# A change to a kernel

A Trainium2 kernel in Tile for eight cores. Each change is traced through the code before it is run; then its result is given, and at the end why.

## The inputs

From the reference program:

~~~python
kernel_name = 'mk_decoder_postln_d1_seqx_r8_076132'
~~~

The reference program's inputs, by name, type and shape, before any split over the cores:

~~~text
x: bfloat16 [16, 56, 256]
ctx_2048: bfloat16 [16, 1500, 256]
L0_attn_w_qkv: bfloat16 [768, 256]
L0_attn_w_out: bfloat16 [256, 256]
L0_attn_w_c1: bfloat16 [64, 256]
L0_attn_w_c2: bfloat16 [1, 64]
L0_xattn_wq: bfloat16 [256, 256]
L0_xattn_bq: bfloat16 [256]
L0_xattn_wkv: bfloat16 [512, 256]
L0_xattn_bkv: bfloat16 [512]
L0_xattn_wp: bfloat16 [256, 256]
L0_xattn_bp: bfloat16 [256]
L0_ffn_gate_w: bfloat16 [256, 8]
L0_ffn_gate_b: bfloat16 [8]
L0_ffn_w1: bfloat16 [8, 256, 1024]
L0_ffn_b1: bfloat16 [8, 1024]
L0_ffn_w2: bfloat16 [8, 1024, 256]
L0_ffn_b2: bfloat16 [8, 256]
~~~

## The kernel

This version passes the check below.

~~~python
import ml_dtypes
import numpy as np
from concourse import mybir
from concourse.kernels.custom_comms.mesh import tile_mesh_allgather_device
F32 = mybir.dt.float32
BF = mybir.dt.bfloat16
I32 = mybir.dt.int32
I8 = mybir.dt.int8
ALU = mybir.AluOpType
AF = mybir.ActivationFunctionType
AX = mybir.AxisListType
ET = mybir.EngineType
S, D, H, DH = 56, 256, 16, 16
M, MP = 1500, 1504
MT = 12
E, F = 8, 1024
NEG = -1e30
CORES = ("core_a", "core_b", "hbm")
def input_shard_spec():
    return {"x": (CORES, None, None), "ctx_2048": (CORES, None, None)}
def _tables():
    inv_freq = (1.0 / np.float32(10000.0) ** (np.arange(0, DH, 2, dtype=np.float32) / np.float32(DH))).astype(np.float32)
    fr = np.outer(np.arange(S, dtype=np.float32), inv_freq).astype(np.float32)
    emb = np.concatenate([fr, fr], axis=-1)
    cos, sin = np.cos(emb), np.sin(emb)
    sgn = np.where(np.arange(DH) % 2 == 0, -1.0, 1.0).astype(np.float32)
    cosT = np.tile(cos.T, (8, 1))
    sinT = np.tile((sin * sgn[None, :]).T, (8, 1))
    p = np.arange(128)
    hmask = (p[:, None] // DH == np.arange(8)[None, :]).astype(np.float32) * (DH ** -0.5)
    kb = np.zeros((128, 2), np.float32)
    kb[92:96, 0] = NEG
    kb[0:4, 1] = NEG
    swap = (p[:, None] == (p[None, :] + 64) % 128).astype(np.float32)
    f = np.concatenate([cosT, sinT, hmask, kb, swap, np.eye(128)], axis=1).astype(np.float32)
    k = p % 64
    q = np.arange(S)
    maskT = np.where((k[:, None] > q[None, :]) | (k[:, None] >= S), NEG, 0.0)
    maskA = np.where(q[None, :] > (p % S)[:, None], NEG, 0.0)
    b = np.concatenate([np.eye(128), maskT, maskA], axis=1).astype(ml_dtypes.bfloat16)
    return f, b
def kernel(tc, ins, outs):
    nc = tc.nc
    out = outs[0]
    x, ctx = ins["x"], ins["ctx_2048"]
    V, A, G, P, SY = nc.vector, nc.scalar, nc.gpsimd, nc.tensor, nc.sync
    with (
        tc.sbuf_pool(name="c", bufs=1) as c,
        tc.sbuf_pool(name="w2", bufs=2) as wk,
        tc.psum_pool(name="psm", bufs=2) as psm,
        tc.psum_pool(name="pso", bufs=1) as pso,
    ):
        scp = {}
        def sc_tile():
            return scp["p"].tile([128, 2, 512], F32, name="sc")
        def hp_tile():
            return scp["p"].tile([128, 8, S], F32, name="hp")[:]
        cache = {}
        def T(shape, dt, name):
            if name not in cache:
                cache[name] = c.tile(shape, dt, name=name)
            return cache[name]
        def bc(ap, axis, shape):
            return ap.unsqueeze(axis).to_broadcast(shape)
        def rows(b):
            return slice(64 * b, 64 * b + S)
        ones = T([128, 128], BF, "ones")
        V.memset(ones[:], 1.0)
        wz = T([128, 512], BF, "wz")
        V.memset(wz[:], 0.0)
        ftab, btab = _tables()
        ft = T([128, ftab.shape[1]], F32, "ft")
        bt = T([128, btab.shape[1]], BF, "bt")
        xT = T([128, 2, 112], BF, "xT")
        wqkvT = T([128, 2, 768], BF, "wqkvT")
        wkvT = T([128, 2, 512], BF, "wkvT")
        woT = T([128, 2, 256], BF, "woT")
        cT = [T([128, 2, MP], BF, f"cT{b}") for b in range(2)]
        cflat = ctx[:, :, :].rearrange("b m d -> (b m) d")
        xn = T([112, 256], BF, "xn")
        SY.dma_start(out=xn[:], in_=x[:, :, :].rearrange("b s d -> (b s) d"))
        SY.dma_start_transpose(wqkvT[:], ins["L0_attn_w_qkv"][:, :])
        A.dma_start(out=bt[:], in_=nc.inline_tensor(btab, name="btab")[:])
        A.dma_start(out=ft[:], in_=nc.inline_tensor(ftab, name="ftab")[:])
        SY.dma_start_transpose(wkvT[:], ins["L0_xattn_wkv"][:, :])
        SY.dma_start_transpose(cT[0][:], cflat[0:MP, :])
        SY.dma_start_transpose(woT[:], ins["L0_attn_w_out"][:, :])
        SY.dma_start_transpose(cT[1][:], cflat[2 * M - MP : 2 * M, :])
        ident, maskT, maskA = bt[:, 0:128], bt[:, 128:184], bt[:, 184:240]
        cosT, sinT = ft[:, 0:56], ft[:, 56:112]
        hmask, kbias, swap, identf = ft[:, 112:120], ft[:, 120:122], ft[:, 122:250], ft[:, 250:378]
        brow = T([128, 1032], BF, "brow")
        wqn = T([128, 2, 256], BF, "wqn")
        wpn = T([128, 2, 256], BF, "wpn")
        b1r = T([128, 128], BF, "b1r")
        gw = T([128, 2, 8], BF, "gw")
        b2t = T([128, 256], BF, "b2t")
        for t in (brow, b1r, b2t):
            V.memset(t[:], 0.0)
        G.dma_start(out=wqn[:], in_=ins["L0_xattn_wq"][:, :].rearrange("(t p) d -> p t d", p=128))
        G.dma_start(out=brow[0:1, 256:768], in_=ins["L0_xattn_bkv"][:].unsqueeze(0))
        G.dma_start(out=brow[0:1, 0:256], in_=ins["L0_xattn_bq"][:].unsqueeze(0))
        G.dma_start(out=wpn[:], in_=ins["L0_xattn_wp"][:, :].rearrange("(t p) d -> p t d", p=128))
        G.dma_start(out=brow[0:1, 768:1024], in_=ins["L0_xattn_bp"][:].unsqueeze(0))
        G.dma_start(out=brow[0:1, 1024:1032], in_=ins["L0_ffn_gate_b"][:].unsqueeze(0))
        G.dma_start(out=b1r[0:64, :], in_=ins["L0_ffn_b1"][:, :].rearrange("e (t p) -> (e t) p", p=128))
        G.dma_start(out=gw[:], in_=ins["L0_ffn_gate_w"][:, :].rearrange("(k p) e -> p k e", p=128))
        G.dma_start(out=b2t[0:8, :], in_=ins["L0_ffn_b2"][:, :])
        w1 = [T([128, 2, F], BF, f"w1_{e}") for e in range(E)]
        w2 = [T([128, 8, D], BF, f"w2_{e}") for e in range(E)]
        for e in range(E):
            SY.dma_start(out=w1[e][:], in_=ins["L0_ffn_w1"][e, :, :].rearrange("(k p) f -> p k f", p=128))
        for e in range(E):
            SY.dma_start(out=w2[e][:], in_=ins["L0_ffn_w2"][e, :, :].rearrange("(t p) d -> p t d", p=128))
        mhalf = T([128, 1], F32, "mhalf")
        V.memset(mhalf[:], -0.5)
        Pt = [T([128, 8, 2, 64], BF, f"Pt{i}") for i in range(3)]
        for t in Pt:
            V.memset(t[:, :, :, S:64], 1.0)
        vs = T([128, 8, 33], BF, "vs")
        V.memset(vs[:, :, 32:33], 1.0)
        vc = [T([128, MT, 8, 33], BF, f"vc{b}") for b in range(2)]
        for b in range(2):
            V.memset(vc[b][:, :, :, 32:33], 1.0)
        res = T([128, 256], BF, "res")
        V.memset(res[:], 0.0)
        rcs = T([128, 4, 8, 1], F32, "rcs")
        oTc = T([128, 2, 2, 64], BF, "oTc")
        x2T = [T([128, 2, 2, 64], BF, f"x2T{i}") for i in range(2)]
        ysT = T([128, E, 2, 2, 64], BF, "ysT")
        cbT = T([128, 128], BF, "cbT")
        for t in (oTc, *x2T, cbT, ysT):
            G.memset(t[:], 0.0)
        def qsteps(src, t, dst, iv, sc):
            V.tensor_scalar(out=t, in0=src, scalar1=iv, scalar2=127.0, op0=ALU.mult, op1=ALU.min)
            V.tensor_scalar(out=dst, in0=t, scalar1=-127.0, scalar2=sc, op0=ALU.max, op1=ALU.mult)
        def qscale(am, sc, iv):
            V.tensor_scalar(out=sc, in0=am, scalar1=1.0 / 127.0, scalar2=1e-8, op0=ALU.mult, op1=ALU.max)
            V.reciprocal(out=iv, in_=sc)
        def qdq_w(src, nm):
            g = 2
            am, sc, iv = T([128, g], F32, nm + "am"), T([128, g], F32, nm + "sc"), T([128, g], F32, nm + "iv")
            t, dq = T([128, g, 256], I8, nm + "qt"), T([128, g, 256], BF, nm + "dq")
            V.tensor_reduce(out=am[:], in_=src[:], axis=AX.X, op=ALU.max, apply_absolute_value=True)
            qscale(am[:], sc[:], iv[:])
            for i in range(g):
                qsteps(src[:, i], t[:, i], dq[:, i], iv[:, i : i + 1], sc[:, i : i + 1])
            tp = psm.tile([128, 2, 256], BF, name="mm")
            for k in range(2):
                for i in range(g):
                    P.transpose(tp[:, k, i * 128 : (i + 1) * 128], dq[:, i, k * 128 : (k + 1) * 128], ident)
            wT = T([128, 2, 256], BF, nm + "T")
            A.copy(out=wT[:], in_=tp[:])
            return wT
        def layernorm(r, o, nm, rw):
            st, mv, rs = T([128, 6], F32, nm + "st"), T([128, 2], F32, nm + "mv"), T([128, 1], F32, nm + "rs")
            V.bn_stats(out=st[rw], in_=r)
            V.bn_aggr(out=mv[rw], in_=st[rw])
            V.tensor_scalar(out=rs[rw], in0=mv[rw, 1:2], scalar1=1e-5, scalar2=None, op0=ALU.add)
            G.tensor_tensor(out=rs[rw], in0=rs[rw], in1=mhalf[rw], op=ALU.pow)
            for d in o if isinstance(o, tuple) else (o,):
                V.tensor_scalar(out=d, in0=r, scalar1=mv[rw, 0:1], scalar2=rs[rw, 0:1], op0=ALU.subtract, op1=ALU.mult)
        def pv_norm(po, dst, i):
            V.reciprocal(out=rcs[:, i], in_=po[:, :, 32:33])
            for h in range(2):
                r = slice(64 * h, 64 * h + 64)
                V.tensor_tensor(out=dst[r], in0=po[r, :, 16 * h : 16 * h + 16], in1=rcs[r, i].to_broadcast([64, 8, 16]), op=ALU.mult)
        n112 = 2 * S
        def neg_max_diag(mx, nm):
            parts = []
            cur = T([128, 8], F32, nm + "cur")
            V.tensor_scalar(out=cur[0:n112], in0=mx, scalar1=-1.0, scalar2=None, op0=ALU.mult)
            for i in range(2):
                hi = T([128, 8], BF, f"{nm}hi{i}")
                V.tensor_copy(out=hi[0:n112], in_=cur[0:n112])
                if i == 0:
                    V.tensor_tensor(out=cur[0:n112], in0=cur[0:n112], in1=hi[0:n112], op=ALU.subtract)
                dm = T([128, 8, n112], BF, f"{nm}dm{i}")
                V.tensor_tensor(out=dm[0:n112], in0=bc(ident[0:n112, 0:n112], 1, [n112, 8, n112]), in1=bc(hi[0:n112], 2, [n112, 8, n112]), op=ALU.mult)
                parts.append(dm)
            return parts
        def add_shift(dst, parts, h, n, start):
            for i, dm in enumerate(parts):
                P.matmul(dst, lhsT=ones[0:n112, 0:n], rhs=dm[0:n112, 4 * h : 4 * h + 4, :].rearrange("k j q -> k (j q)"), start=start and i == 0, stop=False, skip_group_check=True)
        al = slice(0, 128)
        def pair(qt, j):
            return qt[:, 2 * j : 2 * j + 2, :].rearrange("p j q -> p (j q)")
        rq = T([128, 4, 2, S], BF, "rq")
        qb = [[T([128, 8, S], BF, f"qbs{b}{h}") for h in range(2)] for b in range(2)]
        qc = [[T([128, 8, S], BF, f"qbc{b}{h}") for h in range(2)] for b in range(2)]
        def self_front():
            xtp = pso.tile([128, 2, 112], BF, name="ch")
            for k in range(2):
                P.transpose(xtp[:, k, :], xn[:, k * 128 : (k + 1) * 128], ident[0:112, 0:112])
            V.tensor_copy(out=xT[:], in_=xtp[:])
            qk = sc_tile()
            wsw = T([128, 2, 512], BF, "wsw")
            for k in range(2):
                (V.tensor_copy if k else A.copy)(
                    out=wsw[:, k].rearrange("p (j t) -> p j t", t=2), in_=wqkvT[:, k, 0:512].rearrange("p (j t) -> p j t", t=2)[:, :, ::-1]
                )
            for r in range(2):
                for g in range(4):
                    for k in range(2):
                        w = (wsw if r else wqkvT)[:, k, g * 128 : (g + 1) * 128]
                        P.matmul(qk[:, r, g * 112 : (g + 1) * 112], lhsT=w, rhs=xT[:, k, :], start=k == 0, stop=k == 1)
            vps = pso.tile([128, 512], F32, name="ch")
            for b in range(2):
                for k in range(2):
                    P.matmul(vps[rows(b), 0:256], lhsT=xT[:, k, b * S : (b + 1) * S], rhs=wqkvT[:, k, 512:768], start=k == 0, stop=k == 1)
            for b in range(2):
                r = rows(b)
                A.copy(out=vs[r, :, 0:32].rearrange("k p (h d) -> k h p d", h=2), in_=vps[r, 0:256].rearrange("k (h p d) -> k h p d", h=2, p=8))
            t1 = T([128, 8, S], F32, "t1")
            t2 = T([128, 8, S], F32, "t2")
            V.tensor_tensor(out=t1[:], in0=qk[:, 0, 0:448].rearrange("p (g s) -> p g s", s=S), in1=bc(cosT, 1, [128, 8, S]), op=ALU.mult)
            V.tensor_tensor(out=t2[:], in0=qk[:, 1, 0:448].rearrange("p (g s) -> p g s", s=S), in1=bc(sinT, 1, [128, 8, S]), op=ALU.mult)
            V.tensor_tensor(out=rq[:].rearrange("p g b s -> p (g b) s"), in0=t1[:], in1=t2[:], op=ALU.add)
            for h in range(2):
                for b in range(2):
                    V.tensor_tensor(out=qb[b][h][:], in0=bc(rq[:, h, b, :], 1, [128, 8, S]), in1=bc(hmask, 2, [128, 8, S]), op=ALU.mult)
        def self_attn(guard):
            parts = [None, None]
            if guard:
                for b in range(2):
                    sa = psm.tile([128, 8, S], F32, name="mm")
                    P.matmul(sa[0:n112], lhsT=ident[0:n112, 0:n112], rhs=bc(maskA[0:n112], 1, [n112, 8, S]), start=True, stop=False, skip_group_check=True)
                    for h in range(2):
                        for j in range(4):
                            P.matmul(sa[0:n112, 4 * h + j, :], lhsT=pair(qb[b][h], j), rhs=rq[:, 2 + h, b, :], start=False, stop=True, skip_group_check=True)
                    mx = T([128, 8], F32, f"mxs{b}")
                    V.tensor_reduce(out=mx[0:n112], in_=sa[0:n112], axis=AX.X, op=ALU.max)
            ss = sc_tile()
            for h in range(2):
                P.matmul(ss[:, h, 0:448].rearrange("k (p q) -> k p q", q=S), lhsT=ident, rhs=bc(maskT, 1, [128, 8, S]), start=True, stop=False, skip_group_check=True)
            if guard:
                parts = [neg_max_diag(T([128, 8], F32, f"mxs{b}")[0:n112], f"gs{b}") for b in range(2)]
            pt = Pt[0]
            for h in range(2):
                for b in range(2):
                    if guard:
                        add_shift(ss[rows(b), h, 0:448], parts[b], h, S, False)
                    P.matmul(ss[rows(b), h, 0:448], lhsT=rq[:, 2 + h, b, :], rhs=qb[b][h][:], start=False, stop=True, skip_group_check=True)
                A.activation(out=pt[:, :, h, 0:S], in_=ss[:, h, 0:448].rearrange("k (p q) -> k p q", q=S), func=AF.Exp)
            oT = T([128, 2, 2, 64], BF, "oTs")
            for b in range(2):
                po = pso.tile([128, 8, 33], F32, name="ch" if b else "po")
                r = rows(b)
                for p in range(8):
                    P.matmul(po[:, p, :], lhsT=pt[r, p].rearrange("k h q -> k (h q)"), rhs=vs[r, p], start=p == 0, stop=p == 7, skip_group_check=True)
                on = T([128, 8, 16], BF, f"ons{b}")
                pv_norm(po, on, b)
            tp = pso.tile([128, 2, 128], BF, name="ch")
            for b in range(2):
                P.transpose(tp[:, b, :], T([128, 8, 16], BF, f"ons{b}")[:].rearrange("q p d -> q (p d)"), ident)
            V.tensor_copy(out=oT[:].rearrange("p h b q -> p b h q"), in_=tp[:].rearrange("p b (h q) -> p b h q", h=2))
            pr = pso.tile([128, 512], F32, name="ch")
            for h in range(2):
                P.matmul(pr[:, 0:256], lhsT=oT[:, h].rearrange("p b q -> p (b q)"), rhs=woT[:, h, :], start=h == 0, stop=False, skip_group_check=True)
            for b in range(2):
                for k in range(2):
                    P.matmul(pr[rows(b), k * 128 : (k + 1) * 128], lhsT=xT[:, k, b * S : (b + 1) * S], rhs=ident, start=False, stop=True, skip_group_check=True)
            x1 = T([128, 256], F32, "x1")
            layernorm(pr[:, 0:256], x1[:], "l1", al)
            am, sc, iv = T([128, 1], F32, "xam"), T([128, 1], F32, "xsc"), T([128, 1], F32, "xiv")
            V.tensor_reduce(out=am[:], in_=x1[:], axis=AX.X, op=ALU.max, apply_absolute_value=True)
            qscale(am[:], sc[:], iv[:])
            xq = T([128, 256], I8, "xqt")
            x1q = T([128, 256], BF, "x1q")
            qsteps(x1[:], xq[:], x1q[:], iv[:], sc[:])
            x1h = T([128, 2, 256], BF, "x1h")
            x1b = T([128, 256], F32, "x1b")
            G.tensor_tensor(out=x1b[:], in0=x1[:], in1=bpB[:], op=ALU.add)
            G.tensor_copy(out=x1h[:, 0], in_=x1b[:])
            G.tensor_tensor(out=x1h[:, 1], in0=x1b[:], in1=x1h[:, 0], op=ALU.subtract)
            tp = pso.tile([128, 2, 128], BF, name="ch")
            for k in range(2):
                P.transpose(tp[:, k, :], x1q[:, k * 128 : (k + 1) * 128], ident)
            x1T = T([128, 2, 2, 64], BF, "x1T")
            V.tensor_copy(out=x1T[:].rearrange("p k b q -> p k (b q)"), in_=tp[:])
            qps = pso.tile([128, 512], F32, name="ch")
            for h in range(2):
                for k in range(2):
                    P.matmul(qps[:, h * 112 : (h + 1) * 112], lhsT=wqT[:, k, h * 128 : (h + 1) * 128], rhs=x1T[:, k, :, 0:S], start=k == 0, stop=k == 1)
            qs = T([128, 2, 2, S], BF, "qs")
            for h in range(2):
                V.tensor_scalar(out=qs[:, h].rearrange("p b q -> p (b q)"), in0=qps[:, h * 112 : (h + 1) * 112], scalar1=bcol[:, h : h + 1], scalar2=None, op0=ALU.add)
            for b in range(2):
                for h in range(2):
                    V.tensor_tensor(out=qc[b][h][:], in0=bc(qs[:, h, b, :], 1, [128, 8, S]), in1=bc(hmask, 2, [128, 8, S]), op=ALU.mult)
        kT = [T([128, 2, MP], BF, f"kT{b}") for b in range(2)]
        def k_proj(b):
            for lo in range(0, MP, 512):
                n = min(512, MP - lo)
                ps = sc_tile()
                for h in range(2):
                    for k in range(2):
                        P.matmul(ps[:, h, 0:n], lhsT=wkvT[:, k, h * 128 : (h + 1) * 128], rhs=cT[b][:, k, lo : lo + n], start=k == 0, stop=k == 1)
                for h in range(2):
                    A.activation(out=kT[b][:, h, lo : lo + n], in_=ps[:, h, 0:n], func=AF.Identity, bias=bcol[:, 2 + h : 3 + h])
        def v_proj(b, units=range(0, MT, 2)):
            for t0 in units:
                ps = psm.tile([128, 2, 256], F32, name="mm")
                for t in (t0, t0 + 1):
                    n = min(128, MP - t * 128)
                    for k in range(2):
                        P.matmul(ps[0:n, t - t0, :], lhsT=cT[b][:, k, t * 128 : t * 128 + n], rhs=wkvT[:, k, 256:512], start=k == 0, stop=k == 1)
                for t in (t0, t0 + 1):
                    n = min(128, MP - t * 128)
                    dst = vc[b][0:n, t, :, 0:32].rearrange("k p (h d) -> k h p d", h=2)
                    src = ps[0:n, t - t0, :].rearrange("k (h p d) -> k h p d", h=2, p=8)
                    if b == 0:
                        A.copy(out=dst, in_=src)
                    else:
                        V.tensor_tensor(out=dst, in0=src, in1=bvb[0:n, :].rearrange("k (h p d) -> k h p d", h=2, p=8), op=ALU.add)
        def shift_parts(b):
            mx3 = T([128, 8, 3], F32, "mx3")
            c0 = 0 if b == 0 else MP - M
            for h in range(2):
                for j in range(4):
                    for ci in range(3):
                        sa = psm.tile([128, 512], F32, name="mm")
                        P.matmul(sa[0:n112, 0:500], lhsT=pair(qc[b][h], j), rhs=kT[b][:, h, c0 + 500 * ci : c0 + 500 * ci + 500], start=True, stop=True)
                        V.tensor_reduce(out=mx3[0:n112, 4 * h + j, ci : ci + 1], in_=sa[0:n112, 0:500], axis=AX.X, op=ALU.max)
            mx = T([128, 8], F32, "mxc")
            V.tensor_reduce(out=mx[0:n112], in_=mx3[0:n112], axis=AX.X, op=ALU.max)
            return neg_max_diag(mx[0:n112], "gs")
        def scores(b, t, parts=None):
            n = min(128, MP - t * 128)
            ps = sc_tile()
            for h in range(2):
                if parts:
                    add_shift(ps[0:n, h, 0:448], parts, h, n, True)
                P.matmul(ps[0:n, h, 0:448], lhsT=kT[b][:, h, t * 128 : t * 128 + n], rhs=qc[b][h][:].rearrange("p h q -> p (h q)"), start=not parts, stop=True, skip_group_check=True)
            return ps
        def exps(b, t, ps):
            n = min(128, MP - t * 128)
            edge = t == (0 if b else MT - 1)
            kw = dict(bias=kbias[0:n, b : b + 1]) if edge else {}
            A.activation(out=Pt[(MT * b + t) % 3][0:n, :, :, 0:S].rearrange("k p h q -> k h p q"), in_=ps[0:n, :, 0:448].rearrange("k h (p q) -> k h p q", q=S), func=AF.Exp, **kw)
        def pv(b, t, po):
            n = min(128, MP - t * 128)
            pt = Pt[(MT * b + t) % 3]
            for p in range(8):
                P.matmul(po[:, p, :], lhsT=pt[0:n, p].rearrange("k h q -> k (h q)"), rhs=vc[b][0:n, t, p], start=t == 0 and p == 0, stop=t == MT - 1, skip_group_check=True)
        def po_tile():
            return pso.tile([128, 8, 33], F32, name="po")
        def chain0(b, po):
            ocb = T([128, 8, 16], F32, f"oc{b}")
            pv_norm(po, ocb, 2 + b)
            oc = ocb[:].rearrange("q p d -> q (p d)")
            if b == 0:
                V.tensor_tensor(out=oc, in0=oc, in1=bvo[:], op=ALU.add)
            am, sc, iv = T([128, 1], F32, f"oam{b}"), T([128, 1], F32, f"osc{b}"), T([128, 1], F32, f"oiv{b}")
            V.tensor_reduce(out=am[:], in_=oc, axis=AX.X, op=ALU.max, apply_absolute_value=True)
            sw = pso.tile([128, 2], F32, name="ch")
            P.matmul(sw[:, 0:1], lhsT=swap, rhs=am[:], start=True, stop=True)
            V.tensor_tensor(out=am[:], in0=am[:], in1=sw[:, 0:1], op=ALU.max)
            qscale(am[:], sc[:], iv[:])
            oq, oi = T([128, 128], BF, f"oq{b}"), T([128, 128], I8, f"oi{b}")
            qsteps(oc, oi[:], oq[:], iv[:], sc[:])
        def chain1(b):
            tp = pso.tile([128, 128], BF, name="ch")
            P.transpose(tp[:], T([128, 128], BF, f"oq{b}")[:], ident)
            V.tensor_copy(out=oTc[:, :, b, :], in_=tp[:].rearrange("p (h q) -> p h q", h=2))
        def chain2(b):
            pr = pso.tile([128, 256], F32, name="ch")
            for i in range(2):
                P.matmul(pr[:], lhsT=ident, rhs=T([128, 2, 256], BF, "x1h")[:, i, :], start=i == 0, stop=False)
            for h in range(2):
                P.matmul(pr[:], lhsT=oTc[:, h].rearrange("p b q -> p (b q)"), rhs=wpT[:, h, :], start=False, stop=h == 1)
            x2 = T([128, 256], F32, f"x2{b}")
            xh = [T([128, 256], BF, f"xh{b}{i}") for i in range(2)]
            layernorm(pr[:], (xh[0][:], x2[:]), f"l2{b}", al)
            V.tensor_tensor(out=xh[1][:], in0=x2[:], in1=xh[0][:], op=ALU.subtract)
        def chain3(b, i):
            tp = pso.tile([128, 2, 128], BF, name="ch")
            for k in range(2):
                P.transpose(tp[:, k, :], T([128, 256], BF, f"xh{b}{i}")[:, k * 128 : (k + 1) * 128], ident)
            V.tensor_copy(out=x2T[i][:, :, b, 0:S], in_=tp[:, :, 64 * b : 64 * b + S])
        def tok(t, k):
            return t[:, k].rearrange("p b q -> p (b q)")
        def gating0(b):
            gp = pso.tile([128, 8], F32, name="ch")
            P.matmul(gp[:], lhsT=ones[:], rhs=brow[:, 1024:1032], start=True, stop=False)
            for i in range(4):
                P.matmul(gp[:], lhsT=tok(x2T[i // 2], i % 2), rhs=gw[:, i % 2, :], start=False, stop=i == 3)
            lg, mx, g = T([128, 8], F32, f"lg{b}"), T([128, 8], F32, f"mx{b}"), T([128, 3], F32, f"gt{b}")
            V.tensor_copy(out=lg[:], in_=gp[:])
            V.max(out=mx[:], in_=lg[:])
            V.tensor_tensor(out=g[:, 0:1], in0=mx[:, 0:1], in1=mx[:, 1:2], op=ALU.subtract)
        def gating1(b):
            lg, mx, g = T([128, 8], F32, f"lg{b}"), T([128, 8], F32, f"mx{b}"), T([128, 3], F32, f"gt{b}")
            A.activation(out=g[:, 1:2], in_=g[:, 0:1], func=AF.Tanh, scale=0.5)
            c0, c1, cbb = T([128, 8], F32, f"c0{b}"), T([128, 8], F32, f"c1{b}"), T([128, 8], BF, f"cbb{b}")
            V.tensor_scalar(out=g[:, 2:3], in0=g[:, 1:2], scalar1=-0.5, scalar2=0.5, op0=ALU.mult, op1=ALU.add)
            V.tensor_scalar(out=c0[:], in0=lg[:], scalar1=mx[:, 0:1], scalar2=g[:, 1:2], op0=ALU.is_ge, op1=ALU.mult)
            V.tensor_scalar(out=c1[:], in0=lg[:], scalar1=mx[:, 1:2], scalar2=g[:, 2:3], op0=ALU.is_ge, op1=ALU.mult)
            V.tensor_tensor(out=cbb[:], in0=c0[:], in1=c1[:], op=ALU.add)
        def gating2(b, cp):
            cbb = T([128, 8], BF, f"cbb{b}")
            for e in range(E):
                P.matmul(cp[:, e, :], lhsT=cbb[:, e : e + 1].to_broadcast([128, 128]), rhs=ident[:, rows(b)], start=True, stop=True)
            cB = T([128, 8, S], F32, f"cB{b}")
            A.copy(out=cB[:].rearrange("p e q -> p (e q)"), in_=cp.rearrange("p e q -> p (e q)"))
        def ffn_w1(b, e, hp):
            P.matmul(hp, lhsT=b1r[:], rhs=bc(ident[:, 8 * e : 8 * e + 8], 2, [128, 8, S]), start=True, stop=False, skip_group_check=True)
            for f in range(8):
                for k in range(2):
                    P.matmul(hp[:, f, :], lhsT=w1[e][:, k, f * 128 : (f + 1) * 128], rhs=x2T[0][:, k, b, 0:S], start=False, stop=k == 1, skip_group_check=True)
            return hp
        def ffn_act(b, e, ha):
            A.activation(out=T([128, 8, S], BF, f"hs{b}{e}")[:], in_=ha, func=AF.Gelu_apprx_tanh)
        GROUPS = ((0, 4), (4, 7), (7, 8))
        def ffn_w2(b, e, yp):
            hs = T([128, 8, S], BF, f"hs{b}{e}")
            i = e - [g0 for g0, g1 in GROUPS if g0 <= e < g1][0]
            for k in range(2):
                for f in range(8):
                    P.matmul(yp[:, i, k, :], lhsT=w2[e][:, f, k * 128 : (k + 1) * 128], rhs=hs[:, f, :], start=f == 0, stop=f == 7)
        def y_tile():
            return psm.tile([128, 4, 2, S], F32, name="mm")
        def ffn_scale(b, g, yp):
            e0, e1 = GROUPS[g]
            cB = T([128, 8, S], F32, f"cB{b}")
            for k in range(2):
                V.tensor_tensor(out=ysT[:, e0:e1, k, b, 0:S], in0=yp[:, 0 : e1 - e0, k, :], in1=cB[:, e0:e1, :], op=ALU.mult)
        def ffn_acc0(b, fp):
            tp = pso.tile([8, 128], BF, name="ch")
            P.transpose(tp[:], T([128, 8], BF, f"cbb{b}")[:], ident)
            V.tensor_copy(out=cbT[0:8, :], in_=tp[:])
            for i in range(2):
                for k in range(2):
                    P.matmul(fp[:, k * 128 : (k + 1) * 128], lhsT=tok(x2T[i], k), rhs=ident, start=i == 0 and k == 0, stop=False, skip_group_check=True)
            P.matmul(fp[:], lhsT=cbT[:], rhs=b2t[:], start=False, stop=False, skip_group_check=True)
        def ffn_acc(b, g, fp):
            e0, e1 = GROUPS[g]
            for e in range(e0, e1):
                for k in range(2):
                    P.matmul(fp[:, k * 128 : (k + 1) * 128], lhsT=tok(ysT[:, e], k), rhs=ident, start=False, stop=e == E - 1, skip_group_check=True)
        def ffn_end(b, fp):
            layernorm(fp[rows(b), :], res[rows(b)], f"l3{b}", rows(b))
        psc = tc.psum_pool(name="psc", bufs=2)
        scp["p"] = psc.__enter__()
        warm = sc_tile()
        for i in range(7):
            P.matmul(warm[:, i % 2, :], lhsT=ones[:], rhs=wz[:], start=True, stop=True)
        wqT = qdq_w(wqn, "wq")
        self_front()
        bps = psm.tile([128, 512], F32, name="mm")
        for i in range(4):
            P.matmul(bps[:, i : i + 1], lhsT=brow[:, i * 128 : (i + 1) * 128], rhs=ones[:, 0:1], start=True, stop=True)
        P.matmul(bps[:, 128:384], lhsT=ones[:], rhs=brow[:, 512:768], start=True, stop=True)
        for h in range(2):
            P.matmul(bps[64 * h : 64 * h + 64, 384:512], lhsT=ones[:, 0:64], rhs=brow[:, 512 + 128 * h : 640 + 128 * h], start=True, stop=True)
        bcol, bvb = T([128, 4], F32, "bcol"), T([128, 256], F32, "bvb")
        A.copy(out=bcol[:], in_=bps[:, 0:4])
        A.copy(out=bvb[:], in_=bps[:, 128:384])
        bvo, bpB = T([128, 128], F32, "bvo"), T([128, 256], F32, "bpB")
        A.copy(out=bvo[:], in_=bps[:, 384:512])
        bps = psm.tile([128, 256], F32, name="mm")
        P.matmul(bps[:], lhsT=ones[:], rhs=brow[:, 768:1024], start=True, stop=True)
        A.copy(out=bpB[:], in_=bps[:])
        self_attn(False)
        k_proj(0)
        wpT = qdq_w(wpn, "wp")
        v_proj(0)
        k_proj(1)
        with tc.manual_schedule(engines={ET.Activation, ET.PE}):
            steps = {i: [] for i in range(24)}
            for i in range(6):
                steps[2 * i].append(lambda i=i: v_proj(1, [2 * i]))
            ha = {}
            def w1s(b, e, **kw):
                ha[b, e] = ffn_w1(b, e, **kw)
            steps[13].append(lambda: chain0(0, pos[0]))
            steps[15].append(lambda: chain1(0))
            steps[16].append(lambda: chain2(0))
            steps[20].append(lambda: chain3(0, 0))
            steps[21].append(lambda: chain3(0, 1))
            steps[22].append(lambda: gating0(0))
            pos, pss = {}, {}
            for i in range(2):
                pss[i] = scores(0, i)
            for i in range(24):
                b, t = divmod(i, MT)
                exps(b, t, pss[i])
                if i + 2 < 24:
                    pss[i + 2] = scores(*divmod(i + 2, MT))
                if t == 0:
                    pos[b] = po_tile()
                pv(b, t, pos[b])
                for f in steps[i]:
                    f()
            gating1(0)
        psc.__exit__(None, None, None)
        psh = tc.psum_pool(name="psh", bufs=4)
        scp["p"] = psh.__enter__()
        with tc.manual_schedule(engines={ET.Activation}):
            chain0(1, pos[1])
            chain1(1)
            chain2(1)
            chain3(1, 0)
            chain3(1, 1)
            gating0(1)
            for e in range(E):
                w1s(0, e, hp=hp_tile())
                ffn_act(0, e, ha[0, e])
            gating2(0, hp_tile())
            for e in range(E):
                w1s(1, e, hp=hp_tile())
            gating1(1)
            for e in range(E):
                ffn_act(1, e, ha[1, e])
            gating2(1, hp_tile())
            fp = pso.tile([128, 256], F32, name="po")
            ffn_acc0(0, fp)
            for g, (e0, e1) in enumerate(GROUPS):
                yp = y_tile()
                for e in range(e0, e1):
                    ffn_w2(0, e, yp)
                ffn_scale(0, g, yp)
                ffn_acc(0, g, fp)
            ffn_end(0, fp)
            fp = pso.tile([128, 256], F32, name="po")
            ffn_acc0(1, fp)
            for g, (e0, e1) in enumerate(GROUPS):
                yp = y_tile()
                for e in range(e0, e1):
                    ffn_w2(1, e, yp)
                ffn_scale(1, g, yp)
                ffn_acc(1, g, fp)
            ffn_end(1, fp)
        ok, okn = T([128, 32], F32, "ok"), T([128, 1], F32, "okn")
        rc = rcs[:].rearrange("p i j o -> p (i j o)")
        onef = T([128, 1], F32, "onef")
        V.memset(onef[:], 1.0)
        V.tensor_scalar(out=ok[:], in0=rc, scalar1=1e-30, scalar2=None, op0=ALU.is_gt)
        V.scalar_tensor_tensor(out=ok[:], in0=rc, scalar=1e20, in1=ok[:], op0=ALU.is_lt, op1=ALU.mult, accum_out=okn[:])
        cnt = pso.tile([1, 1], F32, name="ch")
        P.matmul(cnt[:], lhsT=okn[:], rhs=onef[:], start=True, stop=True)
        flag = T([1, 1], I32, "flag")
        V.tensor_copy(out=flag[:], in_=cnt[:])
        good = nc.values_load(flag[:], min_val=0, max_val=4096)
        psh.__exit__(None, None, None)
        with tc.If(good < 4096), tc.psum_pool(name="psf", bufs=2) as scp["p"]:
            self_attn(True)
            for b in range(2):
                parts = shift_parts(b)
                po = po_tile()
                for t in range(MT):
                    exps(b, t, scores(b, t, parts))
                    pv(b, t, po)
                chain0(b, po)
                chain1(b)
                chain2(b)
                chain3(b, 0)
                chain3(b, 1)
                gating0(b)
                gating1(b)
                gating2(b, y_tile()[:].rearrange("p a k q -> p (a k) q"))
                for e in range(E):
                    ffn_act(b, e, ffn_w1(b, e, y_tile()[:].rearrange("p a k q -> p (a k) q")))
                fp = pso.tile([128, 256], F32, name="po")
                ffn_acc0(b, fp)
                for g, (e0, e1) in enumerate(GROUPS):
                    yp = y_tile()
                    for e in range(e0, e1):
                        ffn_w2(b, e, yp)
                    ffn_scale(b, g, yp)
                    ffn_acc(b, g, fp)
                ffn_end(b, fp)
        every = T([128, 8, 256], BF, "every")
        tile_mesh_allgather_device(tc, every[:], res[:], "R p f -> S p R f", replica_groups=[list(range(8))])
        for b in range(2):
            (SY, A)[b].dma_start(out=out[:, :, :].rearrange("(r b) s d -> b s r d", b=2)[b], in_=every[rows(b), :, :])
~~~

## The check

Each version is built for the chip and then run in the instruction-level simulator with its race detector on. The run must end, and the outputs must be finite and agree with the reference within bounds. A version can fail by a data race, a semaphore race, a deadlock, NaN or inf, wrong values, a read of memory that it has not written, or a refusal by the build. The simulator fills memory that was never written with NaN and refuses most reads of bytes that still belong to an earlier tile. Tile gives a tile its slot at its first write; tiles of one tag take their slots in the order in which the code first writes them, while other ready work may be reordered; a deadlock over slots is found when the kernel is built.

## Change 1, to the kernel above

~~~diff
--- before.py
+++ after.py
@@ -156,8 +156,7 @@
             st, mv, rs = T([128, 6], F32, nm + "st"), T([128, 2], F32, nm + "mv"), T([128, 1], F32, nm + "rs")
             V.bn_stats(out=st[rw], in_=r)
             V.bn_aggr(out=mv[rw], in_=st[rw])
-            V.tensor_scalar(out=rs[rw], in0=mv[rw, 1:2], scalar1=1e-5, scalar2=None, op0=ALU.add)
-            G.tensor_tensor(out=rs[rw], in0=rs[rw], in1=mhalf[rw], op=ALU.pow)
+            G.scalar_tensor_tensor(out=rs[rw], in0=mv[rw, 1:2], scalar=1e-5, in1=mhalf[rw], op0=ALU.add, op1=ALU.pow)
             for d in o if isinstance(o, tuple) else (o,):
                 V.tensor_scalar(out=d, in0=r, scalar1=mv[rw, 0:1], scalar2=rs[rw, 0:1], op0=ALU.subtract, op1=ALU.mult)
         def pv_norm(po, dst, i):
@@ -403,14 +402,24 @@
                 P.matmul(cp[:, e, :], lhsT=cbb[:, e : e + 1].to_broadcast([128, 128]), rhs=ident[:, rows(b)], start=True, stop=True)
             cB = T([128, 8, S], F32, f"cB{b}")
             A.copy(out=cB[:].rearrange("p e q -> p (e q)"), in_=cp.rearrange("p e q -> p (e q)"))
-        def ffn_w1(b, e, hp):
-            P.matmul(hp, lhsT=b1r[:], rhs=bc(ident[:, 8 * e : 8 * e + 8], 2, [128, 8, S]), start=True, stop=False, skip_group_check=True)
+        def ffn_w1(b, e, hp, pe_bias=False):
+            if pe_bias:
+                P.matmul(hp, lhsT=b1r[:], rhs=bc(ident[:, 8 * e : 8 * e + 8], 2, [128, 8, S]), start=True, stop=False, skip_group_check=True)
             for f in range(8):
                 for k in range(2):
-                    P.matmul(hp[:, f, :], lhsT=w1[e][:, k, f * 128 : (f + 1) * 128], rhs=x2T[0][:, k, b, 0:S], start=False, stop=k == 1, skip_group_check=True)
+                    P.matmul(hp[:, f, :], lhsT=w1[e][:, k, f * 128 : (f + 1) * 128], rhs=x2T[0][:, k, b, 0:S], start=k == 0 and not pe_bias, stop=k == 1, skip_group_check=True)
             return hp
-        def ffn_act(b, e, ha):
-            A.activation(out=T([128, 8, S], BF, f"hs{b}{e}")[:], in_=ha, func=AF.Gelu_apprx_tanh)
+        def ffn_bias(e, hp):
+            ha = T([128, 8, S], F32, f"ha{e % 4}")
+            V.tensor_tensor(out=ha[:], in0=hp, in1=bc(b1T[:, 8 * e : 8 * e + 8], 2, [128, 8, S]), op=ALU.add)
+            return ha[:]
+        def ffn_act(b, e, ha, bias=False):
+            hs = T([128, 8, S], BF, f"hs{b}{e}")
+            if bias:
+                for f in range(8):
+                    A.activation(out=hs[:, f], in_=ha[:, f], func=AF.Gelu_apprx_tanh, bias=b1T[:, 8 * e + f : 8 * e + f + 1])
+            else:
+                A.activation(out=hs[:], in_=ha, func=AF.Gelu_apprx_tanh)
         GROUPS = ((0, 4), (4, 7), (7, 8))
         def ffn_w2(b, e, yp):
             hs = T([128, 8, S], BF, f"hs{b}{e}")
@@ -464,6 +473,10 @@
         self_attn(False)
         k_proj(0)
         wpT = qdq_w(wpn, "wp")
+        b1p = psm.tile([128, 128], BF, name="mm")
+        P.transpose(b1p[:], b1r[:], ident)
+        b1T = T([128, 64], F32, "b1T")
+        A.copy(out=b1T[:], in_=b1p[:, 0:64])
         v_proj(0)
         k_proj(1)
         with tc.manual_schedule(engines={ET.Activation, ET.PE}):
@@ -492,44 +505,94 @@
                 pv(b, t, pos[b])
                 for f in steps[i]:
                     f()
+            psc.__exit__(None, None, None)
+            psh = tc.psum_pool(name="psh", bufs=4)
+            scp["p"] = psh.__enter__()
+            def act0(e):
+                ffn_act(0, e, ha[0, e], True)
+            def w2s(b, e):
+                g = [i for i, (e0, e1) in enumerate(GROUPS) if e0 <= e < e1][0]
+                if e == GROUPS[g][0]:
+                    ys[b, g] = y_tile()
+                ffn_w2(b, e, ys[b, g])
+                if e == GROUPS[g][1] - 1 and b:
+                    ffn_scale(b, g, ys[b, g])
+            ys = {}
+            for e in range(3):
+                w1s(0, e, hp=hp_tile())
+            chain0(1, pos[1])
+            act0(0)
             gating1(0)
-        psc.__exit__(None, None, None)
-        psh = tc.psum_pool(name="psh", bufs=4)
-        scp["p"] = psh.__enter__()
-        with tc.manual_schedule(engines={ET.Activation}):
-            chain0(1, pos[1])
+            w1s(0, 3, hp=hp_tile())
+            act0(1)
+            w1s(0, 4, hp=hp_tile())
+            w2s(0, 0)
             chain1(1)
+            act0(2)
+            w1s(0, 5, hp=hp_tile())
             chain2(1)
+            act0(3)
+            gating2(0, y_tile()[:].rearrange("p a k q -> p (a k) q"))
+            w2s(0, 1)
+            w1s(0, 6, hp=hp_tile())
+            act0(4)
+            w2s(0, 2)
+            w1s(0, 7, hp=hp_tile())
+            act0(5)
+            act0(6)
+            w2s(0, 3)
             chain3(1, 0)
+            act0(7)
+            w2s(0, 4)
             chain3(1, 1)
+            ffn_scale(0, 0, ys[0, 0])
+            w1s(1, 0, hp=hp_tile())
             gating0(1)
-            for e in range(E):
-                w1s(0, e, hp=hp_tile())
-                ffn_act(0, e, ha[0, e])
-            gating2(0, hp_tile())
-            for e in range(E):
-                w1s(1, e, hp=hp_tile())
+            def act1(e):
+                if e in (1, 3, 5):
+                    ffn_act(1, e, ha[1, e], True)
+                else:
+                    ffn_act(1, e, ffn_bias(e, ha[1, e]))
+            w1s(1, 1, hp=hp_tile())
+            act1(0)
             gating1(1)
-            for e in range(E):
-                ffn_act(1, e, ha[1, e])
-            gating2(1, hp_tile())
+            w1s(1, 2, hp=hp_tile())
+            act1(1)
+            w1s(1, 3, hp=hp_tile())
+            act1(2)
+            w2s(0, 5)
+            w1s(1, 4, hp=hp_tile())
+            act1(3)
+            gating2(1, y_tile()[:].rearrange("p a k q -> p (a k) q"))
+            w2s(0, 6)
+            ffn_scale(0, 1, ys[0, 1])
+            w1s(1, 5, hp=hp_tile())
+            act1(4)
+            w1s(1, 6, hp=hp_tile())
+            act1(5)
+            w2s(0, 7)
+            ffn_scale(0, 2, ys[0, 2])
+            w1s(1, 7, hp=hp_tile())
+            act1(6)
+            act1(7)
             fp = pso.tile([128, 256], F32, name="po")
             ffn_acc0(0, fp)
-            for g, (e0, e1) in enumerate(GROUPS):
-                yp = y_tile()
-                for e in range(e0, e1):
-                    ffn_w2(0, e, yp)
-                ffn_scale(0, g, yp)
-                ffn_acc(0, g, fp)
+            ffn_acc(0, 0, fp)
+            ffn_acc(0, 1, fp)
+            w2s(1, 0)
+            w2s(1, 1)
+            ffn_acc(0, 2, fp)
             ffn_end(0, fp)
-            fp = pso.tile([128, 256], F32, name="po")
+            w2s(1, 2)
+            w2s(1, 3)
+            fp = scp["p"].tile([128, 8, S], F32, name="hp")[:].rearrange("p f q -> p (f q)")[:, 0:256]
             ffn_acc0(1, fp)
-            for g, (e0, e1) in enumerate(GROUPS):
-                yp = y_tile()
-                for e in range(e0, e1):
-                    ffn_w2(1, e, yp)
-                ffn_scale(1, g, yp)
-                ffn_acc(1, g, fp)
+            for e in range(4, 7):
+                w2s(1, e)
+            ffn_acc(1, 0, fp)
+            w2s(1, 7)
+            ffn_acc(1, 1, fp)
+            ffn_acc(1, 2, fp)
             ffn_end(1, fp)
         ok, okn = T([128, 32], F32, "ok"), T([128, 1], F32, "okn")
         rc = rcs[:].rearrange("p i j o -> p (i j o)")
@@ -560,7 +623,7 @@
                 gating1(b)
                 gating2(b, y_tile()[:].rearrange("p a k q -> p (a k) q"))
                 for e in range(E):
-                    ffn_act(b, e, ffn_w1(b, e, y_tile()[:].rearrange("p a k q -> p (a k) q")))
+                    ffn_act(b, e, ffn_w1(b, e, y_tile()[:].rearrange("p a k q -> p (a k) q"), True))
                 fp = pso.tile([128, 256], F32, name="po")
                 ffn_acc0(b, fp)
                 for g, (e0, e1) in enumerate(GROUPS):
~~~

### Trace

1. Hunks in order.
(a) `layernorm`: a V add and a G pow become one `G.scalar_tensor_tensor`, reading `mv`, `mhalf`, writing `rs`.
(b) `ffn_w1` gains `pe_bias`; new `ffn_bias` (tiles `ha0`, `ha2`, `ha3`, F32); `ffn_act` gains `bias`.
(c) `b1p` (tag `mm`) and `b1T` [128,64] F32.
(d) The pool switch `psc` to `psh` moves inside the manual schedule of ACT and PE, and the tail is interleaved by hand: tags `hp` (4 slots), `mm` (2), `ch` (1), `po` (1). `gating2` now uses `mm`; the second `fp` uses `hp`.
(e) The fallback passes `True` to `ffn_w1`.

2. Hunk (a). Is the arithmetic the same? `(mv[:,1] + 1e-5) pow mhalf` with `mhalf` at -0.5 is the reciprocal root, as before. `mhalf` is set by `V.memset(mhalf[:], -0.5)` on all rows. All three operands are SBUF F32 [rows,1], so GpSimd touches no PSUM. `mv` is written by `V.bn_aggr` and `rs` is read by V; these are cross-engine edges on tracked tiles. For `rows(1)` every operand starts at partition 64. The Trainium skill does not say whether this instruction form is accepted on GpSimd with pow as the second operator. The old line already used pow there, which lowers the doubt without removing it.

3. Hunk (b), accumulation. Without `pe_bias`, `start=k == 0 and not pe_bias`: for f=0, k=0 starts and k=1 adds; f=1, k=0 clears the bank's bits again. Could that clear an open group? The k loop is inside f, so columns f are finished before f+1 starts, and the PSUM page says that only bits are cleared, not data. For f=7 the same holds. With `pe_bias` the first matmul covers all 448 columns with start and the rest add, as before.

4. Bias layout. `b1r[0:64]` holds row 8e+t, column p. `P.transpose(b1p[:], b1r[:], ident)` gives `b1p[p, 8e+t]`, BF out for BF in, and `b1T` copies columns 0:64 to F32. `w1[e][:, k, f*128:...]` puts hidden unit f*128+p on partition p, so `b1T[:, 8*e+f : 8*e+f+1]` is the right bias: e=0,f=0 column 0; e=7,f=7 column 63. The bias is an SBUF [128,1] operand, legal on ACT. `b1r` rows 64..127 are zeroed by the memset loop. `b1T` is written before the manual block.

5. `ffn_bias`: in0 PSUM, in1 SBUF broadcast, one PSUM tensor input only. Used for e=0,2,4,6,7 of b=1. `ha0` serves e=0 then e=4; V's second write must follow ACT's read for e=0, an edge on one tracked tile, and the ACT read is emitted earlier. Can the returned data be biased twice? `ffn_act(1, e, ffn_bias(...))` leaves `bias=False`, and e=1,3,5 pass True on the raw PSUM. Each is biased once. The fallback biases in PE and passes no bias.

6. Space. New SBUF: 3×1792 + 256 = 5632 B per partition. The old sum: constants, weights, `cT`, `Pt`, `vc`, `ysT` and the like 118732; the two `qdq_w` sets 5168; `rq`, `qb`, `qc`, `wsw`, `t1`, `t2` 13696; guard diagonals 10752; self-attention leftovers about 5824; `kT` 12032; chain and x2 tiles about 5900; `cB` 3584; `hs` 14336; bias tiles 2576; `every` 4096. That is near 196.7 thousand, about 199 thousand with padding of small tiles. With the addition it is about 204 to 205 thousand against about 208 KiB. The gap is more than 5 KiB; the gather's own tiles are not printed. PSUM: `mm` 2 + `ch` 1 + `po` 1 + `hp` 4 = 8 banks, each tile 1792 B at most.

7. Pool switch. `psc.__exit__` now follows step i=23; the last score tiles are read by `exps` for i=22 and 23, emitted before. So `w1s(0,0)` waits on readers that precede it in ACT's order. Whether the exit is allowed inside a manual schedule is not printed.

8. `hp` slots, as a possible cycle, since PE and ACT orders are fixed. It is enough that the readers of the tiles up to n-4 are emitted before tile n. (0,0),(0,1),(0,2),(0,3) take four. (0,4) needs `act0(0)`: emitted before. (0,5) needs `act0(1)`, (0,6) `act0(2)`, (0,7) `act0(3)`: all before. For (1,0) that is `act0(4)`, for (1,1) `act0(5)`, for (1,2) `act0(6)`, for (1,3) `act0(7)`: before. For (1,4) it is `act1(0)`, for (1,5) `act1(1)`, for (1,6) `act1(2)`, for (1,7) `act1(3)`: before. For the 17th, `fp` of b=1, it is (1,4)'s reader, the V add in `act1(4)`: before.

9. `mm` slots. `ys[0,0]` first at `w2s(0,0)`; `gating2(0)` second, freed by its A.copy. `ys[0,1]` at `w2s(0,4)` takes that slot while `ys[0,0]` awaits `ffn_scale(0, 0, ...)`, emitted next. `gating2(1)` takes `ys[0,0]`'s slot after that scale. `ys[0,2]` at `w2s(0,7)` comes after `gating2(1)`'s copy and `ffn_scale(0, 1, ...)`. `ys[1,0]`, `ys[1,1]`, `ys[1,2]` each follow the scale two tiles back; for b=1 `w2s` calls it itself at e=3, 6, 7. The chain always points backwards.

10. Data order. `w2s(0,e)` needs `act0(e)`: e=0..7 each appear before. `ffn_scale(0,0)` needs `cB0` from `gating2(0)`, which needs `cbb0` from `gating1(0)`, emitted after `act0(0)`. ACT reaches the `cB0` copy after `act0(3)`; PE reaches those matmuls after `chain2(1)` and `w1s(0,5)`, which needs only `act0(1)`. No cycle. `w1s(1,0)` follows both `chain3(1, ...)`. `gating1(1)` follows `gating0(1)`; `gating2(1)` follows it. `ch` tiles are read by V within the same helper before the next one is written. `po`: `fp` of b=0 follows `pv_norm` of `pos[1]`.

11. Final sums. Could `ffn_acc(0, g)` read half-written `ysT`? It reads both b columns, but `ysT` is zeroed and only `rows(0)` is kept. `ffn_scale(1,0)` is emitted at `w2s(1,3)`, after all `ffn_acc(0, ...)`. In `fp`, the only start is the first matmul; the second column half finds cleared bits and overwrites. Intervening `w2s` matmuls write other banks, so neither open group loses its bits. For b=1, `ffn_acc(1,0)` follows `w2s(1,3)`, `ffn_acc(1,1)` follows `w2s(1,6)`, `ffn_acc(1,2)` follows `w2s(1,7)`. `fp[:, 0:256]` of the `hp` tile is an access pattern; `fp[:]` and `fp[rows(b), :]` slice it again, as `hp[:, f, :]` does.

12. Weighing. No reversed slot dependency, wrong index or unwritten read was found. What remains is the acceptance of `G.scalar_tensor_tensor` with pow, and the pool exit inside the manual block. The riskiest new access is `fp` in an `hp` slot, closed by `act1(4)` being emitted before it. The forecast is a pass, with a build refusal as the main alternative.

Verdict before the run: it passes the check (chance of passing: 77 in 100).

### Result

The version was refused by the build.

~~~text
ValueError: I-356: Engine Pool is invalid for TensorScalarPtr instruction. Must be DVE. A scalar_tensor_tensor runs only on the Vector engine (DVE), and the compiler refuses the program. Use nc.vector.scalar_tensor_tensor
~~~

## Trying a fix

The message says that a `scalar_tensor_tensor`, named there TensorScalarPtr, runs only on DVE and was given engine Pool. The line is `G.scalar_tensor_tensor(...)` in `layernorm`, which hunk (a) put in place of a V add and a G pow; `G` is `nc.gpsimd`. Step 2 left the acceptance open, with its doubt on pow as second operator, but the engine alone is refused. The only other printed `scalar_tensor_tensor`, at `ok`, is already on V. A repair must supply `(mv[rw, 1:2] + 1e-5)` to the power `mhalf` through accepted forms. Merely changing `G` to `V` would rest on pow in DVE's two-step form, which no printed version uses. The two former instructions passed the check, so only the faulty line is undone and everything else in the change stays.

~~~diff
--- before.py
+++ after.py
@@ -157,5 +157,6 @@
             V.bn_stats(out=st[rw], in_=r)
             V.bn_aggr(out=mv[rw], in_=st[rw])
-            G.scalar_tensor_tensor(out=rs[rw], in0=mv[rw, 1:2], scalar=1e-5, in1=mhalf[rw], op0=ALU.add, op1=ALU.pow)
+            V.tensor_scalar(out=rs[rw], in0=mv[rw, 1:2], scalar1=1e-5, scalar2=None, op0=ALU.add)
+            G.tensor_tensor(out=rs[rw], in0=rs[rw], in1=mhalf[rw], op=ALU.pow)
             for d in o if isinstance(o, tuple) else (o,):
                 V.tensor_scalar(out=d, in0=r, scalar1=mv[rw, 0:1], scalar2=rs[rw, 0:1], op0=ALU.subtract, op1=ALU.mult)
~~~

Both restored instructions were in the passing kernel, and the V to G to V edges lie on the tracked tile `rs`, so the refusal should go. No tile is added, and the SBUF and PSUM totals stand. The early refusal may have hidden a second fault: the exit of `psc` inside the manual schedule, or a slot cycle in the hand-ordered tail. Steps 8 to 10 hold on rereading, so a pass is the likelier outcome. Chance of passing: 83 in 100.

The patched version passed the check.

The run confirms that the build accepts the two restored instructions and that the slot order and pool exit pass with them; nothing was run on a chip. The patch cures the fault and gives up only hunk (a)'s fusion. The forecast's "Steps 8 to 10 hold on rereading" is not exact: step 9's "emitted next" is false, since `chain3(1, 1)` precedes `ffn_scale(0, 0, ys[0, 0])`, and its "scale two tiles back" is false for `ys[1,0]`, though the slot order holds.

## Why change 1 failed

The rule that decides the case comes from the build's message: the instruction itself ties `scalar_tensor_tensor` to the Vector engine, whatever its operators, operands or memory. `layernorm` serves `l1`, `l2` and `l3`, so any of these calls would be refused. Before the change GpSimd received only a plain `tensor_tensor` there, and the Vector engine did the add, so the rule was never touched.

On a chip. The build refuses this version, so no program exists and nothing reaches a chip.

The trace in hindsight. Step 2 reached the line and asked the right question, whether "this instruction form is accepted on GpSimd with pow as the second operator", then weakened it with "The old line already used pow there, which lowers the doubt". That line showed only that `tensor_tensor` with pow is accepted. The refusal is of another instruction on that engine, not of pow. The printed code gave a hint, though no proof: its only earlier use is `V.scalar_tensor_tensor`. Step 12 kept the doubt as part of what remained, yet forecast a pass.

Step 6 is wrong that PSUM tiles are "1792 B at most": several, among them `vps`, the first `bps` and the `v_proj` tile, take 2048 B, still one bank, so the count of 8 banks holds. In step 9 `ffn_scale(0, 0, ...)` is not "emitted next" after `w2s(0, 4)`; `chain3(1, 1)` stands between, and the order still holds. The same step says that `ys[1,0]` follows "the scale two tiles back"; the `mm` tile two back is that of `gating2(1)`, which `A.copy` reads and no scale does. That copy is emitted earlier, so the slot is free all the same. The patched version keeps the slot schedule and pool switch of steps 7 to 11.

To carry over. When a change fuses two instructions into one or moves an instruction to another engine, check that this very instruction is allowed on that engine; an accepted operator such as pow in a different instruction there is no evidence. Here `scalar_tensor_tensor` must be issued on the Vector engine.
